# A change to a kernel

A Trainium2 kernel in raw Bass. Each change is traced through the code before it is run; then its result is given, and at the end why.

## The inputs

From the reference program:

~~~python
kernel_name = 'mk_xattn_ffn_d2_seqx_r8_73e73a'
~~~

The reference program's inputs, by name, type and shape:

~~~text
x: float32 [16, 128, 256]
ctx_2048: float32 [16, 128, 256]
mask_Bx1x2048_fk1: float32 [16, 1, 256]
L0_xattn_Wq: float32 [128, 128]
L0_xattn_bq: float32 [128]
L0_xattn_Wk: float32 [128, 128]
L0_xattn_bk: float32 [128]
L0_xattn_Wv: float32 [128, 128]
L0_xattn_bv: float32 [128]
L0_ffn_shared_w1: float32 [2, 256, 176]
L0_ffn_shared_b1: float32 [2, 176]
L0_ffn_shared_w2: float32 [2, 176, 256]
L0_ffn_shared_b2: float32 [2, 256]
L0_ffn_routed_w1: float32 [16, 256, 176]
L0_ffn_routed_b1: float32 [16, 176]
L0_ffn_routed_w2: float32 [16, 176, 256]
L0_ffn_routed_b2: float32 [16, 256]
L0_ffn_centroids: float32 [16, 256]
L0_ffn_bias: float32 [16]
L1_xattn_decay: float32 []
L1_xattn_W_in: float32 [256, 256]
L1_xattn_b_in: float32 [256]
L1_xattn_W_out: float32 [256, 256]
L1_xattn_b_out: float32 [256]
L1_xattn_gamma: float32 [256]
L1_xattn_beta: float32 [256]
L1_ffn_W_q: float32 [256, 128]
L1_ffn_keys: float32 [2, 64, 64]
L1_ffn_down_embed: float32 [512, 256]
L1_ffn_up_embed: float32 [512, 256]
L1_ffn_gate_w: float32 [256, 1024]
L1_ffn_up_w: float32 [256, 1024]
L1_ffn_down_w: float32 [1024, 256]
~~~

## The kernel

This version passes the check below. Parts that the changes do not touch are left out, as marked.

~~~python
from contextlib import ExitStack
import concourse.bass as bass
from concourse import mybir
from concourse.bass import ds
F32 = mybir.dt.float32
F16 = mybir.dt.float16
BF16 = mybir.dt.bfloat16
U32 = mybir.dt.uint32
ALU = mybir.AluOpType
ACT = mybir.ActivationFunctionType
AX = mybir.AxisListType
P = 128
NB = 16
D = 256
HEADS = 16
HD = P // HEADS
ST = D // P
EPS = 1e-5
NEG = 1e6 * HD ** 0.5
# ... lines 20 to 25 left out
RING = 4
# ... lines 27 to 30 left out
C = D // P
CHUNK = 512
# ... lines 33 to 41 left out
INTER_K = INTER // P
TABLE = 512
TABLE_K = TABLE // P
KEYS = 64
KDIM = 64
def wait(eng, sem, value):
    if not (isinstance(value, int) and value <= 0):
        eng.wait_ge(sem, value)
# ... lines 50 to 53 left out
class Sems:
# ... lines 55 to 60 left out
    def clear(self):
        self._nc.clear_and_free_semaphores(list(self._made.values()))
        self._nc.all_engine_barrier()
def setup_phase(nc, dram, t, scratch, w):
    with ExitStack() as ctx:
        s = Sems(ctx, nc, "setup")
        def sb(name, shape, dt=F32):
            return ctx.enter_context(nc.sbuf_tensor(name, shape, dt))
# ... lines 69 to 93 left out
        ps_mean = ctx.enter_context(nc.psum_tensor("ps_mean", [NB, 4, D], F32))
        turned_table = ctx.enter_context(nc.psum_tensor("turned_table", [P, C, TABLE], F32))
        turned_mask = turned_small[:, 0, 0:ST * NB].rearrange("p (s b) -> p s b", s=ST)
        turned_c = turned_small[:, 1, 0:C * EXPERTS].rearrange("p (c e) -> p c e", c=C)
        for n in ["x_in", "w_in", "mask_in", "other_in", "ident", "w_turned", "w_copied",
                  "mask_turned", "mask_copied", "stats", "moments", "base", "rstd", "shift", "penalty", "penalty_out",
                  "clear", "ones", "small_in", "rows_in", "table_turned", "high", "low",
# ... lines 101 to 113 left out
        def _(sp):
# ... lines 115 to 126 left out
            for i, name in enumerate(("L0_xattn_bq", "L0_xattn_bk")):
                sp.dma_start(t["b_qk"][:, i:i + 1], dram[name].rearrange("(h d) -> d h", d=HD),
# ... lines 129 to 132 left out
            sp.wait_ge(s["penalty"], 1)
            sp.dma_start(scratch["penalty"], penalty[:]).then_inc(s["penalty_out"], 16)
            sp.wait_ge(s["mean"], 3)
            sp.dma_start(scratch["summary"], mean[:, 2, :]).then_inc(s["penalty_out"], 16)
            sp.wait_ge(s["penalty_out"], 32)
            sp.wait_ge(s["x_in"], 16)
            sp.wait_ge(s["other_in"], 48)
            sp.wait_ge(s["small_in"], 16 * len(small_moves))
        @block.gpsimd
        def _(pool):
            pool.memset(t["ident"][:], 0.0).then_inc(s["ident"], 1)
            pool.memset(anti[:], 0.0).then_inc(s["anti"], 1)
            pool.wait_ge(s["ident"], 1)
            pool.affine_select(out=t["ident"][:], in_=t["ident"][:], compare_op=ALU.not_equal, fill=1.0,
                               base=0, pattern=[[-1, P]], channel_multiplier=1).then_inc(s["ident"], 1)
            pool.wait_ge(s["anti"], 1)
            pool.affine_select(out=anti[:], in_=anti[:], compare_op=ALU.not_equal, fill=1.0 / P,
                               base=-(P - 1), pattern=[[1, P]], channel_multiplier=1).then_inc(s["anti"], 1)
            pool.memset(power[:], -0.5).then_inc(s["clear"], 1)
            pool.wait_ge(s["clear"], 1)
            pool.memset(t["v_wide"][:], 0.0).then_inc(s["clear"], 1)
# ... lines 154 to 159 stand in the diff
        def _(pe):
            pe.wait_ge(s["ident"], 2)
            pe.wait_ge(s["w_in"], 48)
            for i in range(3):
                turn = pe.transpose(turned[:, i * P:(i + 1) * P], w_rows[:, i, :], t["ident"][:])
            turn.then_inc(s["w_turned"], 1)
            pe.wait_ge(s["mask_in"], 16)
            for h in range(ST):
                turn = pe.transpose(turned_mask[:, h, :], mask_rows[:, h * P:(h + 1) * P], t["ident"][0:NB, 0:NB])
            turn.then_inc(s["mask_turned"], 1)
            pe.wait_ge(s["proj_in"], 32)
            for i in range(2):
                for k in range(C):
                    for c in range(C):
                        turn = pe.transpose(turned_proj[:, i, c, k * P:(k + 1) * P], proj_rows[:, i, k, c * P:(c + 1) * P], t["ident"][:])
            turn.then_inc(s["proj_turned"], 1)
            pe.wait_ge(s["rows_in"], 32)
            for c in range(C):
                for k in range(TABLE_K):
                    pe.transpose(turned_table[:, c, k * P:(k + 1) * P], rows[:, k, c::C], t["ident"][:])
            pe.wait_ge(s["mask_copied"], 1)
            for c in range(C):
                turn = pe.transpose(turned_c[:, c, :], rows[0:EXPERTS, TABLE_K, c::C], t["ident"][0:EXPERTS, 0:EXPERTS])
# ... lines 183 to 185 left out
            for b in range(NB):
                mm = pe.matmul(ps_mean[:, 0, :], spread[:, b, :], context[:, b, :], start=(b == 0), stop=(b == NB - 1))
            mm.then_inc(s["mean_mm"], 1)
# ... lines 189 to 192 left out
            for i in range(2):
                pe.wait_ge(s["mean"], i + 1)
                for c in range(C):
                    turn = pe.transpose(turned[:, c * NB:(c + 1) * NB], mean[:, i, c * P:(c + 1) * P], t["ident"][0:NB, 0:NB])
# ... lines 197 to 200 left out
                pe.matmul(ps_mean[:, i + 1, :], factors[:, i, :], biases[:, i, :], start=False, stop=True).then_inc(s["mean_mm"], 1)
        @block.scalar
        def _(act):
            act.wait_ge(s["decay_in"], 16)
            act.activation(keep[:, 0:1], decay[:], ACT.Sigmoid).then_inc(s["keep"], 1)
            act.wait_ge(s["w_turned"], 1)
            for i in range(2):
                act.activation(t["w_qkv"][:, i].rearrange("p (d h) -> p h d", d=HD),
                               turned[:, i * P:(i + 1) * P].rearrange("p (h d) -> p h d", d=HD), ACT.Copy).then_inc(s["w_copied"], 1)
            act.activation(t["w_qkv"][:, 2], turned[:, 2 * P:3 * P], ACT.Copy).then_inc(s["w_copied"], 1)
            act.wait_ge(s["mask_turned"], 1)
            act.activation(t["mask_cols"][:], turned_mask, ACT.Copy).then_inc(s["mask_copied"], 1)
            act.wait_ge(s["proj_turned"], 1)
            act.activation(proj_cols[:], turned_proj[:], ACT.Copy).then_inc(s["proj_cols"], 1)
            act.wait_ge(s["table_turned"], 1)
            for src, dst in turned_cuts:
                act.activation(dst[0], src, ACT.Copy, scale=UP).then_inc(s["high"], 1)
            act.wait_ge(s["mask_copied"], 1)
            act.wait_ge(s["w_copied"], 3)
        @block.vector
        def _(dve):
# ... lines 222 to 231 stand in the diff
            n = 1
            for i in range(7):
                dve.wait_ge(s["runs"], i + 1)
                dve.wait_ge(s["keep"], i + 1)
                dve.tensor_scalar(runs[:, n:2 * n], runs[:, 0:n], keep[:, i:i + 1], runs[:, n - 1:n],
                                  ALU.mult, ALU.add).then_inc(s["runs"], 1)
                dve.tensor_tensor(keep[:, i + 1:i + 2], keep[:, i:i + 1], keep[:, i:i + 1], ALU.mult).then_inc(s["keep"], 1)
                n *= 2
            dve.wait_ge(s["runs"], 8)
            dve.wait_ge(s["anti"], 2)
            dve.tensor_tensor(picked[:], runs[:], anti[:], ALU.mult).then_inc(s["weight"], 1)
            dve.wait_ge(s["weight"], 1)
            dve.tensor_reduce(weight[:], picked[:], AX.X, ALU.add).then_inc(s["weight"], 1)
            dve.tensor_reduce(total[:, 0:1], runs[0:1, :], AX.X, ALU.add).then_inc(s["total"], 1)
            dve.wait_ge(s["weight"], 2)
            dve.wait_ge(s["spread"], 1)
            for b in range(NB):
                dve.tensor_copy(spread[:, b, b:b + 1], weight[:]).then_inc(s["spread"], 1)
            dve.wait_ge(s["total"], 1)
            dve.wait_ge(s["factors"], 1)
            dve.tensor_scalar(factors[:, 0, :], factors[:, 1, :], total[:, 0:1], 1.0 / P, ALU.mult, ALU.mult).then_inc(s["factors"], 1)
# ... lines 253 to 261 left out
            dve.scalar_tensor_tensor(out=t["shift"][:], in0=t["moments"][:, :, 0], scalar=-1.0, in1=t["rstd"][:],
                                     op0=ALU.mult, op1=ALU.mult).then_inc(s["shift"], 1)
# ... lines 264 to 269 left out
            for i, (src, dst) in enumerate(turned_cuts):
                dve.wait_ge(s["high"], i + 1)
                dve.scalar_tensor_tensor(out=dst[1], in0=src, scalar=UP, in1=dst[0],
                                         op0=ALU.mult, op1=ALU.subtract).then_inc(s["low"], 1)
            dve.wait_ge(s["shift"], 1)
            dve.wait_ge(s["ones"], 6)
            dve.wait_ge(s["low"], len(turned_cuts))
def attention_phase(nc, dram, t, scratch, w, s):
    LAST = NB - 1
    with ExitStack() as ctx:
        def sb(name, shape, dt):
            return ctx.enter_context(nc.sbuf_tensor(name, shape, dt))
# ... lines 282 to 285 left out
        part = sb("part", [P, 2, 3, D], BF16)
        rest1 = sb("rest1", [P, 2, D], F32)
        v_rows = sb("v_rows", [P, ST, P], F32)
        neg_max = sb("neg_max", [P, 2, ST * HEADS], F32)
        max_part = sb("max_part", [ST * HEADS, 3, P], BF16)
        max_rest = sb("max_rest", [ST * HEADS, 2, P], F32)
        probs = sb("probs", [P, 2, 4, ST, D], F32)
        out_sums = sb("out_sums", [P, 2, D], F32)
        inverse = sb("inverse", [P, D], F32)
        ratio = sb("ratio", [P, D], F32)
        masked = sb("masked", [P, D], F32)
        stats = sb("new_stats", [P, 6], F32)
        moments = sb("new_moments", [P, 2], F32)
        stage = sb("stage", [P, 2, STAGE], F32)
        stack, v_wide = t["stack"], t["v_wide"]
        def ps(name, shape):
            return ctx.enter_context(nc.psum_tensor(name, shape, F32))
        scores = ps("scores", [P, 2, 2 * D])
        scores_t = ps("scores_t", [P, 2, 2 * D])
        sums = ps("sums", [P, 2, 2, D])
        ps_qk = ps("ps_qk", [P, 2, D])
        ps_v = ps("ps_v", [P, 2 * D])
# ... lines 308 to 314 stand in the diff
        block = ctx.enter_context(nc.Block())
        def on(n, j):
            return 0 <= n <= LAST if j is None else True
        def steps(eng, step):
            for k in range(-4, 4):
                step(k, k % RING, None)
            with eng.Fori(1, 3) as j:
                for r in range(RING):
                    step(j * RING + r, r, j)
            for k in range(12, 18):
                step(k, k % RING, None)
        def group(k, r, j, ahead):
            return (k + ahead) // RING if j is None else j + (r + ahead) // RING
        def half(k, r, j, ahead):
            return (k + ahead) // 2 if j is None else 2 * j + (r + ahead) // 2
        def head(u):
            return (u % 4) * 4 + u // 4
        def cut_count(i, c):
            return i + c + 1 + (2 if isinstance(i, int) and i == 9 else 0)
        @block.sync
        def _(sp):
            def step(k, r, j):
                piece = weight_piece(dram, w, stage, k, r, j)
                if piece is not None:
                    i, moves, _ = piece
# ... lines 340 to 343 left out
                if on(n, j):
                    wait_alone(sp, s["masked"], n - 1, s["seen"])
# ... lines 346 to 348 left out
                if on(n, j):
                    if j is not None or k >= 0:
# ... lines 351 to 354 left out
                if on(n, j):
                    slot = (r + 1) % RING
# ... lines 357 to 360 left out
                    sp.dma_start(stack[MAX_ROW:MAX_ROW + 3, slot, 0],
                                 scratch["maxima"].rearrange("a h s t -> a h (s t)")).then_inc(s["max_in"], 16)
                    wait_alone(sp, s["max_in"], 16 * (n + 1), s["seen"])
                n = k + 3
                if on(n, j):
                    slot = (r + 3) % RING
                    wait_alone(sp, s["part2"], n + 1, s["seen"])
                    wait_alone(sp, s["stack_in"], STACK_DMAS * 16 * n, s["seen"])
                    sp.dma_start(scratch["parts"].rearrange("e a d h t -> (d h) (e a) t"), part[:].rearrange("p e a t -> p (e a) t")).then_inc(s["parts_out"], 16)
                    wait_alone(sp, s["parts_out"], 16 * n + 16, s["seen"])
                    if j is None and 0 < n < RING:
                        sp.wait_ge(s["slot_ones"], n)
                        sp.wait_ge(s["slot_zeros"], n)
                    if j is not None or n >= RING:
                        wait_alone(sp, s["prob_mm"], 16 * (n - RING) + 16, s["seen"])
                    for i, m, a in SAME:
                        sp.dma_start(stack[i * HD:(i + m) * HD, slot, 0].rearrange("r h t -> r (h t)"),
                                     scratch["parts"][0, a].rearrange("d h t -> d (h t)").unsqueeze(0)
                                     .broadcast_to([m, HD, HEADS * D])).then_inc(s["stack_in"], 16)
                        sp.dma_start(stack[i * HD:(i + m) * HD, slot, 1].rearrange("r h t -> r (h t)"),
                                     scratch["parts"][1, 0:m].rearrange("a d h t -> (a d) (h t)")).then_inc(s["stack_in"], 16)
                    sp.dma_start(stack[MASK_ROW:MASK_ROW + 1, slot, 1],
                                 scratch["penalty"][ds(n, 1)].unsqueeze(1).broadcast_to([1, HEADS, D])).then_inc(s["stack_in"], 16)
# ... lines 384 to 402 stand in the diff
                if on(n, j):
                    wait(pe, s["xn"], n + 1)
# ... lines 405 to 418 stand in the diff
                            wait(pe, s["stack_in"], STACK_DMAS * 16 * (n + 1))
                        wait(pe, s["max_done"], 16 * n + u - 1)
                        slot = (r + 2) % RING
                        for tt in range(ST):
                            mm = pe.matmul(scores[:, u % 2, tt * D:(tt + 1) * D],
                                           stack[0:MASK_ROW + 1, slot, 0, h, tt * P:(tt + 1) * P],
                                           stack[0:MASK_ROW + 1, slot, 1, h, :], start=True, stop=True)
                        mm.then_inc(s["score_mm"], 1)
                    n = k
                    if on(n, j):
                        if u == 0:
                            wait(pe, s["max_in"], 16 * (n + 1))
                        wait(pe, s["exp"], 16 * n + u - 1)
                        for st in range(ST):
                            mm = pe.matmul(scores_t[:, u % 2, st * D:(st + 1) * D],
                                           stack[0:ROWS, r, 1, h, st * P:(st + 1) * P],
                                           stack[0:ROWS, r, 0, h, :], start=True, stop=True)
                        mm.then_inc(s["prob_mm"], 1)
                    n = k + 1
                    if on(n, j) and u == 1:
                        wait(pe, s["max_done"], 16 * (n + 1))
                        wait(pe, s["v_done"], n)
                        pe.transpose(ps_v[0:ST * HEADS, 256:256 + P], neg_max[:, (r + 1) % 2, :], t["ident"][:]).then_inc(s["max_turned"], 1)
                    if on(n, j) and u == 5:
                        wait(pe, s["max_cut"], 4 * n + 2)
                        for st in range(ST):
                            mm = pe.matmul(ps_v[:, st * P:(st + 1) * P], context[:, (r + 1) % RING, st * P:(st + 1) * P],
                                           t["w_qkv"][:, 2, :], start=True, stop=True)
                        mm.then_inc(s["v_mm"], 1)
            steps(pe, step)
        @block.scalar
        def _(act):
            def step(k, r, j):
                for u in range(HEADS):
                    n = k + 3
                    if u == 1 and on(n, j):
                        wait(act, s["qk_mm"], n + 1)
                        wait(act, s["parts_out"], 16 * n)
                        wait(act, s["rest1"], n)
                        for e in range(2):
                            act.activation(qk[:, e, :], ps_qk[:, e, :], ACT.Identity, bias=t["b_qk"][:, e:e + 1])
                            mm = act.activation(part[:, e, 0, :], ps_qk[:, e, :], ACT.Identity, bias=t["b_qk"][:, e:e + 1])
                        mm.then_inc(s["qk_evac"], 1)
                    n = k
                    if on(n, j):
                        wait(act, s["prob_mm"], 16 * n + u + 1)
                        if u % 4 == 0:
                            wait(act, s["av_done"], 4 * n + u // 4 - 1)
                        act.activation(probs[:, (u // 4) % 2, u % 4], scores_t[:, u % 2, :].rearrange("p (s t) -> p s t", s=ST),
                                       ACT.Exp, scale=HD ** -0.5).then_inc(s["exp"], 1)
                    n = k + 4
                    if u == 10 and on(n, j):
                        wait(act, s["qk_mm"], n - 1)
# ... lines 472 to 480 stand in the diff
                    i, moves, cuts = piece
                    turns = 2 * (j - 1) + r // 2 + 1 if j is not None else 4 + len(moves)
                    act.wait_ge(s[f"piece_in{r % 2}"], 16 * turns)
                    for src, dst, scale in cuts:
                        act.activation(src, src, ACT.Copy, scale=scale).then_inc(s["piece_scaled"], 1)
                    for c, (src, dst, scale) in enumerate(cuts):
                        act.wait_ge(s["piece_scaled"], cut_count(i, c))
                        act.activation(dst[0], src, ACT.Copy).then_inc(s["piece_high"], 1)
            steps(act, step)
        @block.vector
        def _(dve):
            def step(k, r, j):
                for u in range(HEADS):
                    n = k + 2
                    if on(n, j):
                        wait(dve, s["score_mm"], 16 * n + u + 1)
                        if u == 0:
                            wait(dve, s["max_turned"], n - 1)
                        h = head(u)
                        dve.tensor_reduce(neg_max[:, r % 2, h::HEADS],
                                          scores[:, u % 2, :].rearrange("p (s t) -> p s t", s=ST),
                                          AX.X, ALU.max, negate=True).then_inc(s["max_done"], 1)
                    n = k + 1
                    if on(n, j) and u == 2:
                        turned = ps_v[0:ST * HEADS, 256:256 + P]
# ... lines 506 to 513 left out
                        dve.tensor_tensor(max_part[:, 2, :], max_rest[:, 0, :], max_part[:, 1, :], ALU.subtract).then_inc(s["max_cut"], 1)
                    n = k + 3
                    if on(n, j) and u == 3:
                        wait(dve, s["qk_evac"], n + 1)
                        wait(dve, s["part2"], n)
                        dve.tensor_tensor(rest1[:], qk[:], part[:, :, 0], ALU.subtract).then_inc(s["rest1"], 1)
                        wait(dve, s["rest1"], n + 1)
                        wait(dve, s["parts_out"], 16 * n)
                        dve.tensor_copy(part[:, :, 1], rest1[:]).then_inc(s["part1"], 1)
                    n = k + 1
                    if on(n, j) and u == 8:
                        slot = (r + 1) % 2
                        wait(dve, s["v_mm"], n + 1)
                        wait(dve, s["v_done"], n)
                        dve.tensor_tensor(v_rows[:], ps_v[:, 0:2 * P].rearrange("p (s c) -> p s c", s=ST),
                                          t["bv_rows"][:].unsqueeze(1).broadcast_to([P, ST, P]), ALU.add).then_inc(s["v_bias"], 1)
                        wait(dve, s["v_bias"], n + 1)
                        wait(dve, s["av_done"], 4 * (n - 2) + 4)
                        for st in range(ST):
                            dst = v_wide[:, slot, st, 32:].rearrange("p (h c) -> p h c", c=32)[:, :, 0:HD]
                            mm = dve.tensor_scalar(dst, v_rows[:, st, :].rearrange("p (h d) -> p h d", d=HD),
                                                   t["mask_cols"][:, st, ds(n, 1)], None, ALU.mult)
# ... lines 536 to 544 stand in the diff
                        dve.bn_stats(stats[:], t["x"][:, ds(n, 1), :].rearrange("p o d -> p (o d)")).then_inc(s["stats"], 1)
                        wait_alone(dve, s["stats"], n + 1, s["dve_seen"])
                        dve.bn_aggr(moments[:], stats[:]).then_inc(s["moments"], 1)
                        wait(dve, s["moments"], n + 1)
                        dve.tensor_copy(t["moments"][:, ds(n, 1), :].rearrange("p o m -> p (o m)"), moments[:]).then_inc(s["kept"], 1)
                slot = k + 4
                if j is None and 0 < slot < RING:
                    dve.memset(stack[64:ROWS, slot].bitcast(F32), PAIR_OF_ONES).then_inc(s["slot_ones"], 1)
            steps(dve, step)
        @block.gpsimd
        def _(pool):
            pool.sem_inc(s["piece_low"], 2)
            def step(k, r, j):
                n = k + 3
                if on(n, j):
                    wait(pool, s["part1"], n + 1)
                    wait(pool, s["parts_out"], 16 * n)
                    pool.tensor_tensor(part[:, :, 2], rest1[:], part[:, :, 1], ALU.subtract).then_inc(s["part2"], 1)
                slot = k + 4
                if j is None and 0 < slot < RING:
                    wait(pool, s["slot_zeros"], slot - 1)
                    pool.wait_ge(s["part2"], slot)
                    pool.memset(stack[32:64, slot].bitcast(F32), 0.0).then_inc(s["slot_zeros"], 1)
# ... lines 568 to 576 stand in the diff
                    wait(pool, s["masked"], n + 1)
                    x = t["x"][:, ds(n, 1), :].rearrange("p o d -> p (o d)")
                    pool.tensor_tensor(x, x, masked[:], ALU.add).then_inc(s["x1"], 1)
                piece = weight_piece(dram, w, stage, k, r, j)
                if piece is not None:
                    i, _, cuts = piece
                    for c, (src, dst, scale) in enumerate(cuts):
                        pool.wait_ge(s["piece_high"], cut_count(i, c))
                        pool.tensor_tensor(dst[1], src, dst[0], ALU.subtract).then_inc(s["piece_low"], 1)
            steps(pool, step)
def lasting_tensors(ctx, nc):
    def sb(name, shape, dt=F32):
        return ctx.enter_context(nc.sbuf_tensor(name, shape, dt))
    return {
        "x": sb("x", [P, NB, D]),
        "ident": sb("ident", [P, P]),
        "moments": sb("moments", [P, NB, 2]),
        "rstd": sb("rstd", [P, NB]),
    }
def attention_tensors(ctx, nc):
    def sb(name, shape, dt=F32):
        return ctx.enter_context(nc.sbuf_tensor(name, shape, dt))
    return {
        "b_qk": sb("b_qk", [P, 2]),
        "bv_rows": sb("bv_rows", [P, P]),
        "mask_cols": sb("mask_cols", [P, ST, NB]),
# ... lines 603 to 609 stand in the diff
    def room(name, shape, dt):
        return nc.dram_tensor(name, shape, dt, kind="Internal").ap()
    return {
        "penalty": room("penalty_rows", [NB, D], BF16),
        "parts": room("parts_room", [2, 3, HD, HEADS, D], BF16),
        "maxima": room("maxima_room", [3, HEADS, ST, P], BF16),
        "summary": room("summary_room", [NB, D], F32),
    }
def weight_tensors(ctx, nc):
    def sb(name, shape, dt=F16):
        return ctx.enter_context(nc.sbuf_tensor(name, shape, dt))
    return {
        "w1": sb("w1", [P, 2, C, ROUTED_K * P]),
        "w2": sb("w2", [P, 2, ROUTED_K * D]),
        "ws1": sb("ws1", [P, 2, C, SHARED_F]),
        "ws2": sb("ws2", [P, 2, 3, D]),
        "table_down": sb("table_down", [P, 2, C, TABLE]),
        "centroids": sb("centroids", [P, 2, C, EXPERTS]),
        "query": sb("query", [P, 2, C, 2, P]),
        "keys": sb("keys", [P, 2, 2, KEYS]),
        "b2": sb("b2", [P, 2, D]),
        "b1": sb("b1", [P, ROUTED_K], F32),
# ... lines 632 to 636 left out
def weight_piece(dram, w, stage, k, r, j):
    if j is not None:
# ... lines 639 to 679 left out
    def sb(name, shape, dt=F16):
        return ctx.enter_context(nc.sbuf_tensor(name, shape, dt))
# ... lines 682 to 689 left out
def turn_phase(nc, t, w, x_t, s, call, router=None, mixer=None):
    done = call * NB
    SLOTS = 3
    with ExitStack() as ctx:
        normed = ctx.enter_context(nc.sbuf_tensor(f"normed{call}", [P, SLOTS, D], F32))
        base = ctx.enter_context(nc.sbuf_tensor(f"base{call}", [P, NB], F32))
# ... lines 696 to 698 left out
        if router is not None:
# ... lines 700 to 706 left out
        if mixer is not None:
# ... lines 708 to 713 left out
        def _(dve):
            if router is not None:
                dve.tensor_scalar(base[:], t["moments"][:, :, 1], EPS, None, ALU.add).then_inc(s["base"], 1)
            for b in range(NB + 2):
                if mixer is not None and b % TILES == 0 and b < 3 * TILES:
                    for q in range(TILES):
                        mixer.dve_stage(dve, b // TILES, NB - TILES + q, q)
                if mixer is not None and b == 3 * TILES:
                    dve.wait_ge(mixer.s["kept"], NB)
                    dve.wait_ge(mixer.s["rstd"], 3 * NB)
                if b < NB:
                    if router is not None:
# ... lines 726 to 728 left out
                    dve.tensor_scalar(normed[:, b % SLOTS], t["x"][:, b, :], t["moments"][:, b, 0:1], t["rstd"][:, b:b + 1],
                                      ALU.subtract, ALU.mult).then_inc(s["normed"], 1)
# ... lines 731 to 742 left out
        def _(pe):
            for b in range(NB + 2):
                if b < NB:
# ... lines 746 to 748 left out
                    for c in range(C):
                        turn = pe.transpose(turned[:, b % SLOTS, c, 0:P], normed[:, b % SLOTS, c::C], t["ident"][:])
                    turn.then_inc(s["turned"], 1)
                if b > 1 and router is not None:
# ... lines 753 to 755 left out
                    for i, (a, b2, c) in enumerate(products):
                        mm = pe.matmul(router[:, n, :], x_t[:, a, c, n * P:(n + 1) * P], w["centroids"][:, b2, c, :],
                                       start=(i == 0), stop=(i == len(products) - 1))
                    mm.then_inc(s["router"], 1)
            if router is not None:
                pe.wait_ge(s["router"], NB)
def gating_phase(nc, t, w, router, gates):
    with ExitStack() as ctx:
        s = Sems(ctx, nc, "gating")
        def sb(name, shape, dt=F32):
            return ctx.enter_context(nc.sbuf_tensor(name, shape, dt))
# ... lines 767 to 777 left out
        inverse = sb("inverse2", [P, NB])
# ... lines 779 to 795 left out
        def _(dve):
# ... lines 797 to 814 left out
            dve.tensor_tensor(kept[:], score[:], member[:], ALU.mult).then_inc(s["step"], 1)
# ... lines 816 to 820 left out
            dve.reciprocal(inverse[:], floor[:]).then_inc(s["step"], 1)
            dve.wait_ge(s["step"], TOP + 6)
            for b in range(NB):
                dve.tensor_scalar(gate[:, b], kept[:, b, :].unsqueeze(2).broadcast_to([P, EXPERTS, P // EXPERTS]),
                                  inverse[:, b:b + 1], None, ALU.mult).then_inc(s["gate"], 1)
        @block.tensor
        def _(pe):
            for b in range(NB):
                pe.wait_ge(s["gate"], b + 1)
                turn = pe.transpose(turned[:, b // 4, b % 4, :], gate[:, b].rearrange("p e r -> p (e r)"), t["ident"][:])
# ... lines 831 to 843 left out
class SecondAttention:
    def __init__(self, ctx, nc, t, w):
        def sb(name, shape):
            return ctx.enter_context(nc.sbuf_tensor(name, shape, F32))
        self.t, self.w, self.s = t, w, Sems(ctx, nc, "mix")
        self.sums = sb("sums_all", [P, NB, D])
# ... lines 850 to 857 left out
    def dve_stage(self, dve, stage, b, q):
        t, w, s = self.t, self.w, self.s
        sums, y, stats, moments, base, rstd = self.sums, self.y, self.stats, self.moments, self.base, self.rstd
# ... lines 861 to 872 left out
        elif stage == 1:
            dve.wait_ge(s["rstd"], order(0) + 1)
            dve.tensor_scalar(yq, x, moments[:, 0, q, 0:1], rstd[:, 0, q:q + 1], ALU.subtract, ALU.mult).then_inc(s["y"], 1)
            dve.wait_ge(s["y"], y_order(b, 0) + 1)
            dve.tensor_tensor(yq, yq, row(sums, b), ALU.add).then_inc(s["y"], 1)
            dve.wait_ge(s["y"], y_order(b, 1) + 1)
            take_moments(1, yq)
        else:
            dve.wait_ge(s["rstd"], order(1) + 1)
            dve.scalar_tensor_tensor(out=yq, in0=yq, scalar=moments[:, 1, q, 0:1], in1=w["gamma"][:],
                                     op0=ALU.subtract, op1=ALU.mult).then_inc(s["y"], 1)
            dve.wait_ge(s["y"], y_order(b, 2) + 1)
            dve.wait_ge(s["beta"], b + 1)
            dve.scalar_tensor_tensor(out=x, in0=yq, scalar=rstd[:, 1, q:q + 1], in1=x,
                                     op0=ALU.mult, op1=ALU.add).then_inc(s["mixed"], 1)
# ... lines 888 to 899 left out
def experts_phase(nc, dram, t, w, x_t, gates, scratch, mixer):
    UNITS = 3 + ROUTED_K
    AHEAD = 3
    with ExitStack() as ctx:
        s = Sems(ctx, nc, "moe")
        m = mixer.s
        def sb(name, shape, dt=F32):
            return ctx.enter_context(nc.sbuf_tensor(name, shape, dt))
# ... lines 908 to 914 left out
        QUARTER = INTER // 4
        stage = sb("stage2", [P, 2 * C * QUARTER + INTER_K * D // 4 + D])
        ps_h = ctx.enter_context(nc.psum_tensor("ps_h", [P, 4, CHUNK], F32))
        ps_o = ctx.enter_context(nc.psum_tensor("ps_o", [P, TILES, 2 * D], F32))
# ... lines 919 to 922 left out
        def mlp_quarter(j):
# ... lines 924 to 931 left out
            at, n = 2 * C * QUARTER, INTER_K * D // 4
            v = stage[:, at:at + n]
            moves.append((v, dram["L1_ffn_down_w"].rearrange("(p i) d -> p (i d)", p=P)[:, ds(j * n, n)]))
            cuts.append((v, [w["down"][:, a, ds(j * n, n)] for a in range(2)]))
            v = stage[:, at + n:at + n + D]
# ... lines 937 to 948 left out
        def tiles(eng, j, body, mix=None):
            for base in range(3):
                body(base, 0)
            if mix is not None:
# ... lines 953 to 956 left out
            with eng.Fori(TILES if mix is not None else 0, 6) as v:
# ... lines 958 to 962 left out
        def _(sp):
            sp.dma_start(mixer.sums[:], scratch["summary"].partition_broadcast(P)).then_inc(m["rows_in"], 16)
# ... lines 965 to 971 left out
        def _(pe):
            pe.wait_ge(s["gate_low"], 1)
            pe.sem_inc(s["down_mm"], AHEAD)
            def up(i, j):
                pe.wait_ge(s["relu"], i.n + 1)
                rows = i.rows
                for k, (a, b) in enumerate(HIGH_LOW):
                    for c in range(C):
                        if i.shared is None:
# ... lines 981 to 983 left out
                        mm = pe.matmul(ps_h[0:rows, i.buf, :], lhs, x_t[:, b, c, ds(j * CHUNK, CHUNK)],
                                       start=(k == 0 and c == 0), stop=(k == 2 and c == C - 1))
                mm.then_inc(s["up_mm"], 1)
            def down(i, j, first=False, last=False):
                pe.wait_ge(s["low"], i.n + 1 + AHEAD)
                rows = i.rows
                for q in range(TILES):
                    if first:
                        for k, (a, b) in enumerate(HIGH_LOW):
                            pe.matmul(ps_o[:, q, 0:D], gate_part[:, a, ds(j * CHUNK + q * P, P)], w["b2"][:, b, :],
                                      start=(k == 0), stop=False, skip_group_check=True)
                    for k, (a, b) in enumerate(HIGH_LOW):
                        rhs = w["w2"][:, b, ds(i.routed * D, D)] if i.shared is None else w["ws2"][0:rows, b, i.shared, :]
                        mm = pe.matmul(ps_o[:, q, 0:D], hidden[0:rows, i.buf, a, q * P:(q + 1) * P], rhs,
                                       start=False, stop=(last and k == 2), skip_group_check=True)
                mm.then_inc(s["down_mm"], 1)
# ... lines 1000 to 1010 left out
        def _(act):
            act.activation(gate_part[:, 0, :], gates[:], ACT.Copy).then_inc(s["gate_high"], 1)
            act.sem_inc(s["relu"], AHEAD)
            def relu_of(i):
# ... lines 1015 to 1017 left out
                bias = w["bs1"][0:rows, i.shared:i.shared + 1] if i.shared is not None else w["b1"][:, ds(i.routed, 1)]
                act.activation(relu[0:rows, i.buf, :], ps_h[0:rows, i.buf, :], ACT.Relu, bias=bias, scale=DOWN).then_inc(s["relu"], 1)
            def high(i, j):
                rows = i.rows
                act.wait_ge(s["down_mm"], i.n + 1)
                if i.shared is None:
# ... lines 1024 to 1026 left out
                src = gated if i.shared is None else relu
# ... lines 1028 to 1046 left out
        def _(dve):
            dve.wait_ge(s["gate_high"], 1)
            dve.tensor_tensor(gate_part[:, 1, :], gates[:], gate_part[:, 0, :], ALU.subtract).then_inc(s["gate_low"], 1)
            def chunk(j, mixes):
                def body(base, v):
                    i = Tile(j, base, v)
                    if i.shared is None:
                        dve.wait_ge(s["relu"], i.n + 1 + AHEAD)
                        dve.wait_ge(s["low"], i.n + 1)
                        dve.tensor_tensor(gated[:, i.buf, :], relu[:, i.buf, :], gates[:, ds(j * CHUNK, CHUNK)],
                                          ALU.mult).then_inc(s["gated"], 1)
                    for c in CUTS_AT.get(base, ()):
                        dve.wait_ge(s["mlp_high"], MLP_CUTS * j + c + 1)
                        src, dst = mlp_quarter(j)[1][c]
                        dve.scalar_tensor_tensor(out=dst[1], in0=src, scalar=UP, in1=dst[0],
                                                 op0=ALU.mult, op1=ALU.subtract).then_inc(s["mlp_low"], 1)
# ... lines 1063 to 1065 left out
                for q in range(TILES):
                    x = row(t["x"], j * TILES + q)
                    dve.scalar_tensor_tensor(out=x, in0=ps_o[:, q, 0:D], scalar=DOWN, in1=x,
                                             op0=ALU.mult, op1=ALU.add).then_inc(m["added"], 1)
            dve.tensor_scalar(grown[:], t["rstd"][:], 1.0, None, ALU.add).then_inc(s["grown"], 1)
            dve.scalar_tensor_tensor(out=shift[:], in0=t["moments"][:, :, 0], scalar=-1.0, in1=t["rstd"][:],
                                     op0=ALU.mult, op1=ALU.mult).then_inc(s["grown"], 1)
# ... lines 1073 to 1081 left out
        def _(pool):
# ... lines 1083 to 1088 left out
            def chunk(j, mixes):
                def body(base, v):
                    i = Tile(j, base, v)
                    pool.wait_ge(s["high"], i.n + 1)
                    src = gated if i.shared is None else relu
# ... lines 1094 to 1103 left out
def query_phase(nc, t, w, x_t, routing, best):
    SETS = 2 * TOKENS // P
    with ExitStack() as ctx:
        s = Sems(ctx, nc, "query")
        q = ctx.enter_context(nc.sbuf_tensor("q_line", [P, 2 * TOKENS], F16))
        ps_q = ctx.enter_context(nc.psum_tensor("ps_q", [P, 2, CHUNK], F32))
        ps_r = ctx.enter_context(nc.psum_tensor("ps_r", [P, 4, CHUNK], F32))
# ... lines 1111 to 1115 left out
        def _(pe):
            for n in range(2 * CHUNKS):
                j, r = n // 2, n % 2
                wait(pe, s["low"], n - 1)
                for k, (a, b) in enumerate(HIGH_LOW):
                    for c in range(C):
                        mm = pe.matmul(ps_q[:, n % 2, :], w["query"][:, a, c, r, :], x_t[:, b, c, j * CHUNK:(j + 1) * CHUNK],
                                       start=(k == 0 and c == 0), stop=(k == 2 and c == C - 1))
                mm.then_inc(s["query_mm"], 1)
            pe.wait_ge(s["low"], 2 * CHUNKS)
            for n in range(SETS):
                for a in range(2):
                    mm = pe.matmul(ps_r[:, n // 8, (n % 8) * KEYS:(n % 8 + 1) * KEYS], q[:, n * P:(n + 1) * P],
                                   w["keys"][:, a, n // NB, :], start=(a == 0), stop=(a == 1))
                if n % 8 == 7:
                    mm.then_inc(s["key_mm"], 1)
# ... lines 1132 to 1144 left out
        def _(dve):
            for n in range(2 * CHUNKS):
# ... lines 1147 to 1149 left out
                dve.scalar_tensor_tensor(out=part, in0=ps_q[KDIM:P, n % 2, :], scalar=DOWN, in1=part,
                                         op0=ALU.mult, op1=ALU.subtract).then_inc(s["low"], 1)
# ... lines 1152 to 1156 left out
def ffn_phase(nc, dram, t, w, x_t, routing, best):
    with ExitStack() as ctx:
        s = Sems(ctx, nc, "ffn")
        def sb(name, shape, dt=F32):
            return ctx.enter_context(nc.sbuf_tensor(name, shape, dt))
# ... lines 1162 to 1166 left out
        inverse = sb("inverse3", [P, NB])
# ... lines 1168 to 1179 left out
        ps_e = ctx.enter_context(nc.psum_tensor("ps_e", [P, 2, TABLE], F32))
        ps_o = ctx.enter_context(nc.psum_tensor("ps_out", [P, TILES // 2, 2, D], F32))
# ... lines 1182 to 1188 left out
        def _(pe):
            def product(out, lhs, rhs, start, stop):
                for k, (a, b) in enumerate(HIGH_LOW):
                    for c in range(C):
                        mm = pe.matmul(out, lhs(a, c), rhs(b, c), start=(start and k == 0 and c == 0), stop=(stop and k == 2 and c == C - 1))
                return mm
            def up(i, j):
                n = j * K + i
                pe.wait_ge(s["prod"], n + 1)
                for which, name in ((0, "gate"), (1, "up")):
                    product(ps_g[:, i % 2, which, :], lambda a, c: w[name][:, a, c, i * P:(i + 1) * P],
                            lambda b, c: x_t[:, b, c, ds(j * CHUNK, CHUNK)], True, True).then_inc(s[name + "_mm"], 1)
            def down(i, j):
# ... lines 1202 to 1205 left out
                for q in range(TILES):
                    for k, (a, b) in enumerate(HIGH_LOW):
                        mm = pe.matmul(ps_o[:, q // 2, q % 2, :], hidden[:, i % 2, a, q * P:(q + 1) * P],
                                       w["down"][:, b, i * D:(i + 1) * D], start=(i == 0 and k == 0 and q % 2 == 0),
                                       stop=False, skip_group_check=True)
                mm.then_inc(s["down_mm"], 1)
# ... lines 1212 to 1216 left out
            def turn(q, j):
                pe.wait_ge(s["weight"], j * TILES + q + 2)
                for k in range(TABLE_K):
                    mm = pe.transpose(ps_e[:, q % 2, k * P:(k + 1) * P], weight[:, q % 2, k * P:(k + 1) * P], t["ident"][:])
                mm.then_inc(s["turned"], 1)
            def rows(q, j):
                pe.wait_ge(s["wt_low"], j * TILES + q + 3)
                for k, (a, b) in enumerate(HIGH_LOW):
                    for i in range(TABLE_K):
                        mm = pe.matmul(ps_o[:, q // 2, q % 2, :], weight_t[:, q % 2, a, i, :], w["table_up"][:, b, i, :],
                                       start=False, stop=(q % 2 == 1 and k == 2 and i == TABLE_K - 1), skip_group_check=True)
                mm.then_inc(s["row_mm"], 1)
# ... lines 1229 to 1269 left out
        def _(dve):
# ... lines 1271 to 1289 left out
            dve.reciprocal(inverse[:], total[:]).then_inc(s["total"], 1)
# ... lines 1291 to 1297 left out
            with dve.Fori(0, CHUNKS) as j:
                for i in range(K):
# ... lines 1300 to 1303 left out
                    dve.scalar_tensor_tensor(out=prod[:, i % 2, :], in0=ps_g[:, i % 2, 1, :], scalar=DOWN, in1=act_g[:, i % 2, :],
                                             op0=ALU.mult, op1=ALU.mult).then_inc(s["prod"], 1)
                    if i % 2 == 0:
# ... lines 1307 to 1309 left out
                        dve.tensor_tensor(pair_exp[:], *table_pairs(key_exp, m), ALU.mult).then_inc(s["pair_exp"], 1)
                        dve.wait_ge(s["pair_sum"], m + 1)
                        dve.wait_ge(s["pair_exp"], m + 1)
                        dve.scalar_tensor_tensor(out=picks[:, 0:TABLE - 1], in0=pair_sum[:].rearrange("p i j -> p (i j)")[:, 0:TABLE - 1],
                                                 scalar=top[:, ds(m, 1), 7:8].rearrange("p o k -> p (o k)"),
                                                 in1=pair_exp[:].rearrange("p i j -> p (i j)")[:, 0:TABLE - 1], op0=ALU.is_ge, op1=ALU.mult,
# ... lines 1316 to 1321 left out
                        dve.scalar_tensor_tensor(out=weight[:, q % 2, :], in0=picks[:],
                                                 scalar=inverse[:, ds(m, 1)], in1=act_e[:, q % 2, :],
                                                 op0=ALU.mult, op1=ALU.mult).then_inc(s["weight"], 1)
# ... lines 1325 to 1331 left out
                for q in range(TILES):
                    x = t["x"][:, ds(j * TILES + q, 1), :].rearrange("p o d -> p (o d)")
                    dve.scalar_tensor_tensor(out=x, in0=ps_o[:, q // 2, q % 2, :], scalar=DOWN, in1=x,
                                             op0=ALU.mult, op1=ALU.add).then_inc(s["added"], 1)
# ... lines 1336 to 1349 left out
def two_layers(nc, dram):
    scratch = scratch_tensors(nc)
    with ExitStack() as ctx:
# ... lines 1353 to 1357 left out
        with ExitStack() as inner:
# ... lines 1359 to 1362 left out
            sems.clear()
        w.update(mlp_tensors(ctx, nc))
        x_t = ctx.enter_context(nc.sbuf_tensor("x_t", [P, 2, C, TOKENS], F16))
        mixer = SecondAttention(ctx, nc, t, w)
        with nc.sbuf_tensor("gates", [P, TOKENS], F32) as gates:
            with nc.psum_tensor("router", [P, NB, EXPERTS], F32) as router:
# ... lines 1369 to 1384 left out
def kernel(**inputs):
# ... lines 1386 to 1390 left out
    for name in INPUTS:
# ... lines 1392 to 1395 left out
        dram[name] = nc.dram_tensor(f"in_{name}_dram", a.shape, mybir.dt.from_np(a.dtype), kind="ExternalInput").ap()
    dram["out"] = nc.dram_tensor("out_0_dram", (NB, P, D), F32, kind="ExternalOutput").ap()
    two_layers(nc, dram)
    return run_bass_kernel_spmd(nc, [arrays], core_ids=[0]).results[0]["out_0_dram"]
~~~

## The check

Each version is built for the chip and then run in the instruction-level simulator with its race detector on. The run must end, and the outputs must be finite and agree with the reference within bounds. A version can fail by a data race, a semaphore race, a deadlock, NaN or inf, wrong values, a read of memory that it has not written, or a refusal by the build. The simulator fills memory that was never written with NaN and refuses most reads of bytes that still belong to an earlier tile.

## Change 1, to the kernel above

~~~diff
--- before.py
+++ after.py
@@ -154,6 +154,10 @@
             pool.wait_ge(s["clear"], 2)
             pool.memset(t["stack"][32:64, 0].bitcast(F32), 0.0).then_inc(s["clear"], 1)
             pool.wait_ge(s["clear"], 3)
+            for slot in range(2):
+                for st in range(ST):
+                    pool.memset(t["v_wide"][:, slot, st, 32:].rearrange("p (h c) -> p h c", c=32)[:, :, HD:2 * HD], 1.0).then_inc(s["clear"], 1)
+                    pool.wait_ge(s["clear"], 4 + ST * slot + st)
             pool.wait_ge(s["base"], 1)
             pool.tensor_tensor(t["rstd"][:], base[:], power[:], ALU.pow).then_inc(s["rstd"], 1)
         @block.tensor
@@ -222,10 +226,14 @@
             dve.memset(spread[:], 0.0).then_inc(s["spread"], 1)
             dve.memset(runs[:, 0:1], 1.0).then_inc(s["runs"], 1)
             dve.memset(factors[:, 1, :], 1.0).then_inc(s["factors"], 1)
-            dve.memset(t["ones_wide"][:], 0.0).then_inc(s["ones"], 1)
+            dve.memset(t["sort"][:], 0.0).then_inc(s["ones"], 1)
             dve.wait_ge(s["ones"], 1)
-            for g in range(4):
-                dve.memset(t["ones_wide"][:, g, g * HD:(g + 1) * HD], 1.0).then_inc(s["ones"], 1)
+            dve.wait_ge(s["ident"], 2)
+            rows_of = t["ident"][:].rearrange("p (q g w d) -> p q g w d", q=4, g=2, w=2)
+            for which in range(2):
+                for a in range(2):
+                    channels = t["sort"][:, which, a, :].rearrange("p (q a g d) -> p q a g d", q=4, a=2, g=2)
+                    dve.tensor_copy(channels[:, :, a], rows_of[:, :, :, which]).then_inc(s["ones"], 1)
             dve.memset(t["stack"][64:ROWS, 0].bitcast(F32), PAIR_OF_ONES).then_inc(s["ones"], 1)
             dve.wait_ge(s["mask_in"], 16)
             dve.tensor_scalar(penalty[:], mask_rows[:], -1.0, NEG, ALU.add, ALU.mult).then_inc(s["penalty"], 1)
@@ -308,7 +316,7 @@
         for n in ["ctx_in0", "ctx_in1", "ctx_in2", "ctx_in3", "xn", "qk_mm", "qk_evac", "rest1", "part1", "part2", "parts_out",
                   "stack_in", "v_mm", "v_bias", "v_done", "max_mm", "max_done", "max_turned", "max_cut",
                   "max_out", "max_in", "score_mm", "prob_mm", "exp", "av_done",
-                  "sums_evac", "inverse", "ratio", "masked", "x1", "mask_in0", "mask_in1", "piece_in0", "piece_in1",
+                  "sums_evac", "inverse", "ratio", "masked", "x1", "sorted", "mask_in0", "mask_in1", "piece_in0", "piece_in1",
                   "piece_scaled", "piece_high", "piece_low",
                   "slot_ones", "slot_zeros", "stats", "moments", "kept", "dve_seen"]:
             s[n]
@@ -384,19 +392,17 @@
             steps(sp, step)
         @block.tensor
         def _(pe):
-            def values(g, piece, n, r):
-                which, st = divmod(piece, ST)
-                if piece == 0:
+            def values(g, st, n, r):
+                if st == 0:
                     wait(pe, s["exp"], 16 * n + 4 * g + 4)
                     if g == 0:
                         wait(pe, s["sums_evac"], n - 1)
                         wait(pe, s["v_done"], n + 1)
                 for q in range(4):
-                    at = 32 + 32 * (4 * q + g) - HD * g
-                    w = v_wide[:, r % 2, st, at:at + 32] if which == 0 else t["ones_wide"][:, g, :]
-                    mm = pe.matmul(sums[32 * q:32 * q + 32, r % 2, which, :], w, probs[:, g % 2, q, st, :],
-                                   start=(g == 0 and piece == 0), stop=(g == 3 and st == ST - 1), skip_group_check=True)
-                if piece == 3:
+                    at = 32 + 32 * (4 * q + g) - 16 * (g % 2)
+                    mm = pe.matmul(sums[32 * q:32 * q + 32, r % 2, g // 2, :], v_wide[:, r % 2, st, at:at + 32], probs[:, g % 2, q, st, :],
+                                   start=(g == 0 and st == 0), stop=(g % 2 == 1 and st == ST - 1), skip_group_check=True)
+                if st == ST - 1:
                     mm.then_inc(s["av_done"], 1)
             def step(k, r, j):
                 n = k + 3
@@ -405,14 +411,23 @@
                     slot = (r + 3) % RING
                     wait(pe, s[f"ctx_in{slot}"], 16 * (group(k, r, j, 3) + 1))
                     wait(pe, s["qk_evac"], n)
+                    wait(pe, s["ratio"], k - 1)
                     pe.matmul(ps_qk[:, 0, :], t["w_qkv"][:, 0, :], xn[:, (r + 3) % 2, :], start=True, stop=True)
                     pe.matmul(ps_qk[:, 1, :], t["w_qkv"][:, 1, :], context[:, slot, :], start=True, stop=True).then_inc(s["qk_mm"], 1)
                 for u in range(HEADS):
                     h = head(u)
-                    if u >= 5 and on(k, j):
+                    if u >= 5 and (u - 5) % 4 < ST and on(k, j):
                         values((u - 5) // 4, (u - 5) % 4, k, r)
-                    elif u < 5 and on(k - 1, j):
-                        values(*((3, u - 1) if u else (2, 3)), k - 1, r + 3)
+                    if u in (1, 2) and on(k - 1, j):
+                        values(3, u - 1, k - 1, r + 3)
+                    n = k - 1
+                    if u == 8 and on(n, j):
+                        wait(pe, s["sums_evac"], n + 1)
+                        wait(pe, s["qk_evac"], k + 4 if j is not None else min(k + 4, NB))
+                        for which in range(2):
+                            for a in range(2):
+                                mm = pe.matmul(ps_qk[:, which, :], t["sort"][:, which, a, :], out_sums[:, a, :], start=(a == 0), stop=(a == 1))
+                        mm.then_inc(s["sorted"], 1)
                     n = k + 2
                     if on(n, j):
                         if u == 0:
@@ -472,9 +487,9 @@
                         act.activation(xn[:, r % 2, :], t["x"][:, ds(n, 1), :].rearrange("p o d -> p (o d)"), ACT.Identity,
                                        scale=t["rstd"][:, ds(n, 1)], bias=t["shift"][:, ds(n, 1)]).then_inc(s["xn"], 1)
                     n = k - 1
-                    if u == 5 and on(n, j):
+                    if u == 4 and on(n, j):
                         wait(act, s["av_done"], 4 * n + 4)
-                        wait(act, s["ratio"], n)
+                        wait(act, s["sorted"], n)
                         act.activation(out_sums[:], sums[:, (r + 3) % 2], ACT.Copy).then_inc(s["sums_evac"], 1)
                 piece = weight_piece(dram, w, stage, k, r, j)
                 if piece is not None:
@@ -536,9 +551,11 @@
                         mm.then_inc(s["v_done"], 1)
                     n = k - 1
                     if on(n, j) and u == 12:
-                        wait(dve, s["sums_evac"], n + 1)
-                        wait(dve, s["ratio"], n)
-                        dve.reciprocal(inverse[:], out_sums[:, 1, :]).then_inc(s["inverse"], 1)
+                        wait(dve, s["sorted"], n + 1)
+                        dve.reciprocal(inverse[:], ps_qk[:, 1, :]).then_inc(s["inverse"], 1)
+                        wait(dve, s["inverse"], n + 1)
+                        wait(dve, s["masked"], n)
+                        dve.tensor_tensor(ratio[:], ps_qk[:, 0, :], inverse[:], ALU.mult).then_inc(s["ratio"], 1)
                     n = k - 2
                     if on(n, j) and u == 14:
                         wait_alone(dve, s["x1"], n + 1, s["dve_seen"])
@@ -568,9 +585,7 @@
                     pool.wait_ge(s["slot_zeros"], slot)
                 n = k - 1
                 if on(n, j):
-                    wait(pool, s["inverse"], n + 1)
                     wait(pool, s["x1"], n)
-                    pool.tensor_tensor(ratio[:], out_sums[:, 0, :], inverse[:], ALU.mult).then_inc(s["ratio"], 1)
                     wait(pool, s["ratio"], n + 1)
                     wait(pool, s[f"mask_in{(r + 3) % 2}"], 16 * (half(k, r, j, -1) + 1))
                     pool.tensor_tensor(masked[:], ratio[:], mask_t[:, (r + 3) % 2, :], ALU.mult).then_inc(s["masked"], 1)
@@ -603,7 +618,7 @@
         "w_qkv": sb("w_qkv", [P, 3, P]),
         "stack": sb("stack", [ROWS, RING, 2, HEADS, D], BF16),
         "v_wide": sb("v_wide", [P, 2, ST, (HEADS + 1) * 32]),
-        "ones_wide": sb("ones_wide", [P, 4, 32]),
+        "sort": sb("sort", [P, 2, 2, P]),
         "shift": sb("shift", [P, NB]),
     }
 def scratch_tensors(nc):
~~~

### Trace

**Step 1. Inventory.**
- Setup, Pool: four memsets of 1.0 into `v_wide` columns HD:2*HD of each head, counting on `clear`.
- Setup, DVE: `ones_wide` is replaced by `sort`, zeroed, then filled by four copies from `ident`, counting on `ones`.
- A new semaphore, `sorted`.
- PE `values`: one product per (g, st); window shift 16*(g%2); output `sums[.., r%2, g//2, :]`.
- PE step: `wait(pe, s["ratio"], k - 1)` before the qk products; at u == 8 a sort product into `ps_qk`.
- ACT: the evacuation of `sums` moves to u == 4, and its `ratio` wait becomes `sorted`.
- DVE u == 12: reciprocal and ratio now read `ps_qk`.
- Pool: the ratio product and the `inverse` wait leave.
- `attention_tensors`: `sort` [P,2,2,P], 2048 B against 512 B.

**Step 2. Ones in v_wide.** `clear` is 1 after `power`, 2 after the `v_wide` zeroing, 3 after the stack. The waits `4 + ST * slot + st` give 4, 5, 6, 7, one per memset. The zeroing is awaited by `clear` 2, so the ones land afterwards. The later write `dst = ...[:, :, 0:HD]` leaves columns 8 to 15 alone. Each head therefore holds values, ones, then 16 zeros.

**Step 3. Sort table.** `ones` reaches 1, then 5 after four copies, 6 after the stack memset, which matches `dve.wait_ge(s["ones"], 6)`. `ident` 2 comes from Pool's first instructions, which depend on nothing of DVE, so no cycle. Element: `sort[p, which, a, 32q+16a+8g+d]` is 1 for p = 32q+16g+8·which+d. The views have at most three free dims. The destinations are disjoint.

**Step 4. Do the windows agree with the table?** For even g, rows 32q+0..7 take values and 8..15 ones. For odd g the window begins 16 columns earlier, inside the previous head's zeros, so values land at 16..23 and ones at 24..31. The result column half is g//2. The table sends half a, row 32q+16g'+8·which+d, to channel 8·(4q+2a+g')+d. The former layout was 32q+8g+d, the same order. Numbers agree.

**Step 5. Accumulation flags.** `sums[:, r%2]` is 2·256·4 = 2 KiB, one bank. `start` at g = 0, st = 0 clears each quadrant's bits over the bank; the second half's first product, at g = 2, finds clear bits and overwrites, as the Trainium skill's PSUM page describes. In `ps_qk`, group which = 0 is finished before which = 1 starts and clears bits. No partial sum is lost.

**Step 6. Can the new waits lock?** Take step k. PE at u == 8 needs `sums_evac` k; ACT does that at u == 4 after `av_done` 4k, which PE reaches at u == 2, and `sorted` k-1 from the step before. `qk_evac` k+4 comes from ACT u == 1. DVE u == 12 needs `sorted` k and `masked` k-1, from Pool's step k-1. PE's opening wait, `ratio` k-1, is DVE's step k-1 u == 12, whose `score_mm` prerequisites PE issued in step k-1. Values at u = 13, 14 need `exp` 16k+12, available after u = 11. It runs forward.

**Step 7. `ps_qk` in the middle.** At k = 6: qk products of n = 9 wait for `qk_evac` 9 and `ratio` 5, so the DVE reads of sorted n = 4 are over. The sort of n = 5 waits for `qk_evac` 10, so ACT's reads of qk are over. Those two waits cover both turnovers.

**Step 8. `ps_qk` in the tail.** Question: what orders the sort of n = k-1 after DVE's read of the sort of n = k-2? Directly, only `wait(pe, s["ratio"], k - 1)`, and it stands inside `n = k + 3; if on(n, j):`. With LAST = 15 it runs up to k = 12. The sort runs up to k = 16.
- k = 13: the score products (n = 15) are live; at u = 7 PE waits for `max_done` 246, incremented by DVE in its step 13, after the step 12 ratio on DVE's FIFO. Covered.
- k = 14: PE at u == 5 waits `max_cut` 4*15+2, set in DVE's step 14 u == 2, later than the step 13 ratio. Covered.
- k = 15: k+1 and k+2 are off. `v_done` 16 is DVE's step 14 u == 8, before the u == 12 ratio. `max_in` 256 stems from SP step 14; the n of its `masked` wait is left out.
- k = 16: only the values of n = 15 and the sort remain.

**Step 9. Does anything indirect reach k = 16?** The read in question is DVE's step 15, `dve.tensor_tensor(ratio[:], ps_qk[:, 0, :], ...)`, giving `ratio` 15. PE's step 16 waits are `exp` 256, `sums_evac` 16 and `qk_evac` 16. ACT's evacuation waits `av_done` 64 and `sorted` 15. `sorted` 15 precedes DVE's read rather than following it. `exp` depends on `prob_mm` and `av_done`. `v_done` 16 and `max_in` 256 descend from DVE step 14 at the latest. SP's `masked` wait tops out at n-1 = 14, one short of what follows `ratio` 15. The removed `wait(act, s["ratio"], n)` would have supplied this link; `wait(act, s["sorted"], n)` only protects `out_sums`.

So the PE write `ps_qk[:, which, :]` at k = 16 and DVE's reciprocal and ratio reads at k = 15 touch the same bank with no chain between them. In time the reads will probably finish early, since PE has seven u turns left first, but nothing enforces it.

**Step 10. Remaining places.** `ratio` is rewritten after `masked` n, so Pool's read is over. `inverse` is rewritten after one of DVE's own waits, on `v_bias` or `stats`, for an instruction that it issued after the read. Each DVE operation reads one PSUM operand, which is legal. `out_sums` is reused after `sorted` n. `sums` reuse keeps `sums_evac` n-1. Growth is 1536 B; the total cannot be formed.

**Step 11. Weighing.** Values, counts and progress should hold. The fault is the missing order on `ps_qk` in the last steps: certain as a missing edge at k = 16, and open at k = 15 as far as printed lines show. A detector that follows semaphores should report PE's sort write against DVE's read, a data race in PSUM.

Verdict before the run: it fails with a data race (chance of passing: 14 in 100).

### Result

The version failed with a data race.

~~~text
PsumBankConflict: PSUM bank conflict (core 0): PE WRITE(ps_qk) and the earlier DVE READ(ps_qk) both use PSUM bank 6, partitions 0-31, and nothing orders them: the earlier instruction is DVE instruction #553 and engine PE is only synchronized with DVE instructions through #551.
Prior Instruction I-4919 : DVE TensorTensor wait:S[att_masked]>=13 out=[dt.float32@ratio_set:[[256, 128], [1, 256]]] in=[dt.float32@ps_qk_set:[[512, 128], [1, 256]], dt.float32@inverse_set:[[256, 128], [1, 256]]] op=AluOpType.mult  update:S[att_ratio]++1
Current Instruction I-2890 :  PE Matmult wait:S[att_qk_evac]>=16 out=[dt.float32@ps_qk_set:[[512, 128], [1, 256]]] in=[dt.float32@out_sums_set:[[512, 128], [1, 256]], dt.float32@sort_set:[[512, 128], [1, 128]]] start_tensor_calc=True stop_tensor_calc=False tile_size=(128, 128) tile_position=(0, 0) 
~~~

## Trying a fix

Steps 8 and 9 found it. `att_masked>=13` marks the DVE ratio of n = 13 in step 14; the PE write is the sort of n = 14 at k = 15, step 8's open case. Both sorts, k = 15 and 16, need `ratio` n immediately beforehand.

~~~diff
--- before.py
+++ after.py
@@ -425,4 +425,5 @@
                         wait(pe, s["sums_evac"], n + 1)
                         wait(pe, s["qk_evac"], k + 4 if j is not None else min(k + 4, NB))
+                        wait(pe, s["ratio"], n)
                         for which in range(2):
                             for a in range(2):
~~~

`ratio` n counts DVE's last read of the previous sort, so every sort, the tail included, follows it. DVE's step k-1 needs nothing from PE's step k, so no cycle arises; up to k = 12 the wait repeats the opening one. No space or count changes. The remaining risk is a fault in the last steps or a later phase that the early stop hid. Chance of passing: 87 in 100.

The patched version passed the check.

The pass bears out the missing order between DVE's read and PE's next sort; both tail sorts now carry it, though neither was tested alone, and the patched version was not run on a chip. The patch cures the fault and keeps the whole change. It gives up only a tail sort overtaking the previous ratio; up to k = 14 that order already existed. By step 9, the same order could also be made in ACT's evacuation, by waiting there for `ratio` n in place of `sorted` n; that was not run.

## Why change 1 failed

In the kernel before the change DVE never read `ps_qk`: the reciprocal and the product read `out_sums`, so no such order was needed. The Trainium skill's PSUM page says to guard by bank and quadrant with semaphores, and that an overlapping PE write and VectorE read raises an error and mostly gives the reader wrong data. A chip is therefore exposed whenever the two overlap or the write comes first; how often that would happen was not measured.

The trace in hindsight. Step 8 decided it: the guard ends at k = 12 while sorts run to k = 16. Its k = 15 case was left open because the n of SP's `masked` wait is left out; the message settles that no order existed there, and that pair is reported. Step 9's pair at k = 16 has no run of its own; its bound of 14 on SP's `masked` wait holds for any n that `on(n, j)` admits, so it does not need that unseen n. Step 9 did not follow ACT's `piece_in` waits, which precede the evacuation on the same engine and whose source is partly left out. The patched version orders both.

Incomplete in step 9: "PE has seven u turns left first". After the sort at k = 15 PE has u = 9 to 15 left, seven turns, and then u = 0 to 7 at k = 16, eight more before the next sort, of which only u = 1 and 2 issue products. Step 8's `max_cut` count at k = 14 rested partly on left-out increments; the printed wait for `max_done` 256 at u == 1 already follows the step 13 ratio.

To carry over. When a PSUM bank gains a second user in a software pipeline, check that some wait, direct or through other engines, orders its reuse in every step in which that reuse happens, the draining steps included, where a wait inside an earlier stage's `on(n, j)` is no longer issued.
